# A change to a kernel

A Trainium2 kernel in raw Bass. Each change is traced through the code before it is run; then its result is given, and at the end why.

## The inputs

From the reference program:

~~~python
kernel_name = 'mk_seq_postln_d1_jaxref_r4_5dc73c'
_drawn_inputs = setup_inputs
def setup_inputs(seed: int=0):
    np.random.seed(seed)
    _w = jnp.asarray
    def _L0_attn_setup():
        import jax, jax.numpy as jnp
        import numpy as np
        B, L, D = (8, 1024, 256)
        key = jax.random.key(seed)
        k1, k2, k3, k4, k5 = jax.random.split(key, 5)
        s = 1.0 / np.sqrt(D)
        return {'x': jax.random.normal(k1, (B, L, D), dtype=jnp.float32), 'Wg': jax.random.uniform(k2, (1, D), dtype=jnp.float32, minval=-s, maxval=s), 'bg': jax.random.uniform(k3, (1,), dtype=jnp.float32, minval=-s, maxval=s), 'Wout': jax.random.uniform(k4, (D, D), dtype=jnp.float32, minval=-s, maxval=s), 'bout': jax.random.uniform(k5, (D,), dtype=jnp.float32, minval=-s, maxval=s)}
    _L0_attn_in = _L0_attn_setup()
    def _L0_ffn_setup():
        import jax, jax.numpy as jnp
        import numpy as np
        DIM = 256
        def _reference_tuple_inner(x, W_r, W_k, W_v, mu_r, mu_k):
            B, T, C = x.shape
            x_prev = jnp.concatenate([jnp.zeros((B, 1, C), x.dtype), x[:, :-1, :]], axis=1)
            xr = mu_r * x + (1.0 - mu_r) * x_prev
            xk = mu_k * x + (1.0 - mu_k) * x_prev
            r = jax.nn.sigmoid(jnp.einsum('btc,dc->btd', xr, W_r))
            k = jnp.einsum('btc,dc->btd', xk, W_k)
            k_act = jnp.square(jax.nn.relu(k))
            out = r * jnp.einsum('btc,dc->btd', k_act, W_v)
            new_state = x[:, -1, :]
            return (out, new_state)
        key = jax.random.key(seed)
        ks = jax.random.split(key, 6)
        B, T, C = (8, 512, DIM)
        x = jax.random.normal(ks[0], (B, T, C), dtype=jnp.float32)
        s = 1.0 / np.sqrt(C)
        W_r = jax.random.uniform(ks[1], (C, C), jnp.float32, -s, s)
        W_k = jax.random.uniform(ks[2], (C, C), jnp.float32, -s, s)
        W_v = jax.random.uniform(ks[3], (C, C), jnp.float32, -s, s)
        mu_r = jax.random.uniform(ks[4], (C,), jnp.float32)
        mu_k = jax.random.uniform(ks[5], (C,), jnp.float32)
        return {'x': x, 'W_r': W_r, 'W_k': W_k, 'W_v': W_v, 'mu_r': mu_r, 'mu_k': mu_k}
    _L0_ffn_in = _L0_ffn_setup()
    _d = {'L0_attn_x': _L0_attn_in['x'], 'L0_attn_Wg': _L0_attn_in['Wg'], 'L0_attn_bg': _L0_attn_in['bg'], 'L0_attn_Wout': _L0_attn_in['Wout'], 'L0_attn_bout': _L0_attn_in['bout'], 'L0_ffn_W_r': _L0_ffn_in['W_r'], 'L0_ffn_W_k': _L0_ffn_in['W_k'], 'L0_ffn_W_v': _L0_ffn_in['W_v'], 'L0_ffn_mu_r': _L0_ffn_in['mu_r'], 'L0_ffn_mu_k': _L0_ffn_in['mu_k']}
    _x0 = _d['L0_attn_x']
    _d['L0_attn_x'] = jax.random.normal(jax.random.fold_in(jax.random.key(seed), 1), (2, 2048, 256), dtype=_x0.dtype)
    del _x0
    return _d
def setup_inputs(seed=0):
    import zlib
    import numpy as np
    out = dict(_drawn_inputs(seed))
    spreads = {}
    factors = {'L0_ffn_W_r': 3.084, 'L0_ffn_mu_r': 6.452}
    for name, (base, spread) in spreads.items():
        noise = np.random.default_rng([zlib.crc32(name.encode()), seed]).standard_normal(out[name].shape)
        drawn = base * np.exp(spread * noise) if base else spread * noise
        out[name] = jnp.asarray(drawn.astype(out[name].dtype))
    for name, factor in factors.items():
        out[name] = (out[name] * factor).astype(out[name].dtype)
    return out
~~~

## The kernel

This version passes the check below. Lines that stand in the diff are not repeated here, as marked.

~~~python
from contextlib import ExitStack
import concourse.bass as bass
from concourse import mybir
P = 128
GROUP = 512
TILES = GROUP // P
# ... lines 7 to 13 stand in the diff
    def after(self, n=1):
        return Step(self.j + (self.b + n) // 2, (self.b + n) % 2)
    def count(self, each=1, part=None):
        return (self.j * 2 + self.b) * each + (each if part is None else part)
def build(nc, x, Wg, bg, WoutT, bout, WrT, WkT, WvT, mus, out):
    B, T, C = x.shape
    HALVES = C // P
    STEPS = B * T // GROUP
    assert B == 2 and C == 2 * P and T % GROUP == 0 and STEPS >= 6
    x_steps = x.rearrange("b (j k p) c -> b j p k c", p=P, k=TILES)
    out_steps = out.rearrange("b (j k p) c -> b j p k c", p=P, k=TILES)
# ... lines 25 to 32 stand in the diff
            return ctx.enter_context(nc.semaphore(name))
        wout = sb("wout", [P, HALVES, C])
        wk = sb("wk", [P, HALVES, C])
# ... lines 36 to 42 stand in the diff
        ident = sb("ident", [P, P])
        minus_half = sb("minus_half", [P, TILES])
        minus_one = sb("minus_one", [P, TILES])
        eps = sb("eps", [P, TILES])
# ... lines 47 to 53 stand in the diff
        hidden = [sb(f"hidden{b}", [P, HALVES, GROUP]) for b in range(2)]
        y_tok = [sb(f"y_tok{b}", [P, TILES, C]) for b in range(2)]
        shifted = [sb(f"shifted{b}", [P, 2, HALVES, GROUP + 1]) for b in range(2)]
        out_tok = [sb(f"out_tok{b}", [P, TILES, C]) for b in range(2)]
        dot_terms = sb("dot_terms", [P, 2, TILES, C])
        z1 = sb("z1", [P, TILES, C])
        z2 = sb("z2", [P, TILES, C])
        stats = sb("stats", [P, 2, TILES, 6])
# ... lines 62 to 69 stand in the diff
        pair_gx_attn = [psum(f"pair_gx_attn{h}", [P, GROUP]) for h in range(2)]
# ... lines 71 to 76 stand in the diff
        s_mu = sem("s_mu")
        s_wk = sem("s_wk")
        s_wr = sem("s_wr")
        s_wv = sem("s_wv")
        s_ident = sem("s_ident")
# ... lines 82 to 96 stand in the diff
        s_mom1 = sem("s_mom1")
        s_ln1 = sem("s_ln1")
        s_y = sem("s_y")
        s_yT = sem("s_yT")
        s_carry = sem("s_carry")
        s_shift = sem("s_shift")
        s_mix_k = sem("s_mix_k")
        s_mix_r = sem("s_mix_r")
# ... lines 105 to 110 stand in the diff
        s_rv = sem("s_rv")
        s_z2 = sem("s_z2")
        s_st2 = sem("s_st2")
        s_mom2 = sem("s_mom2")
# ... lines 115 to 150 stand in the diff
            gp.memset(ident[:, :], 0.0).then_inc(s_const, 1)
            pool.wait_ge(s_const, 1)
            gp.affine_select(out=ident[:, :], in_=ident[:, :], compare_op=ALU.not_equal, fill=1.0, base=0,
                             pattern=[[-1, P]], channel_multiplier=1).then_inc(s_ident, 1)
# ... lines 155 to 169 stand in the diff
                gp.tensor_tensor(norm[:, n, 1, :], moments[:, n, :, 0], minus_one[:, :], ALU.mult).then_inc(s_small, 1)
                pool.wait_ge(s_small, step.count(4, 2))
# ... lines 172 to 227 stand in the diff
                act.wait_ge(s_gate, step.count())
                sc.activation(gate[b][:, 2, :], gate[b][:, 1, :], ACT.Identity, scale=-1.0, bias=1.0).then_inc(s_one_minus, 1)
                for k in range(TILES):
                    last = sc.activation(gated_x[b][:, k, :], x_tok[b][:, k, :], ACT.Copy, scale=gate[b][:, 1, k:k + 1])
                last.then_inc(s_gx, 1)
# ... lines 233 to 245 stand in the diff
                for h in range(HALVES):
                    act.wait_ge(s_yT, step.count(2, h + 1))
                    for n in range(2):
# ... lines 249 to 296 stand in the diff
                last.then_inc(s_dot, 1)
# ... lines 298 to 306 stand in the diff
                                         hidden[b][:, h, GROUP - 1:GROUP], ALU.mult, ALU.add).then_inc(s_scan, 1)
            def tile_stats(n, z, s_ready, s_st, s_mom, step):
                for k in range(TILES):
                    if k % 2 == 0:
                        dve.wait_ge(s_ready, step.count(2, k // 2 + 1))
                    last = v.bn_stats(stats[:, n, k, :], z[:, k, :])
                last.then_inc(s_st, 1)
                dve.wait_ge(s_st, step.count())
                v.tensor_copy(settled_dve[:, :], stats[:, n, 0, 0:1])
# ... lines 316 to 327 stand in the diff
                        dve.wait_ge(s_shift, step.count(2, h + 1))
                        v.scalar_tensor_tensor(out=mixed[:, n, h, :], in0=pair_yT_r[h][:, :], scalar=mu[:, n, h:h + 1],
                                               in1=shifted[step.b][:, n, h, 0:GROUP], op0=ALU.mult,
                                               op1=ALU.add).then_inc(s_mix, 1)
            def gate_v(step):
                for h in range(2):
                    dve.wait_ge(s_v, step.count(2, h + 1))
                    dve.wait_ge(s_sig, step.count(2, h + 1))
                    v.tensor_tensor(pair(rv, h), pair_k_v[h][:, :], pair(r_gate, h), ALU.mult).then_inc(s_rv, 1)
# ... lines 337 to 350 stand in the diff
            dve.wait_ge(s_gate_w, 32)
            gate_dot(Step(0, 0))
# ... lines 353 to 384 stand in the diff
                                           gated_x[b][:, k, h * P:(h + 1) * P], ident[:, :])
                    last.then_inc(s_gx_t, 1)
            def token_product(banks, lhs, w, s_done):
                for h in range(2):
                    for k in (2 * h, 2 * h + 1):
                        for c in range(HALVES):
# ... lines 391 to 402 stand in the diff
                        last = t.transpose(pair_yT_r[h][:, k * P:(k + 1) * P],
                                           y_tok[step.b][:, k, h * P:(h + 1) * P], ident[:, :])
# ... lines 405 to 411 stand in the diff
                        last = t.matmul(pair_k_v[h][:, :], wk[:, c, h * P:(h + 1) * P], mixed[:, 0, c, :],
                                        start=(c == 0), stop=(c == HALVES - 1))
                    last.then_inc(s_k, 1)
            def r_product(step):
# ... lines 416 to 445 stand in the diff
    import concourse.bacc as bacc
    from concourse.bass_utils import run_bass_kernel_spmd
    nc = bacc.Bacc("TRN2", target_bir_lowering=False, num_devices=1)
    arrays = {
        "x": L0_attn_x, "Wg": L0_attn_Wg, "bg": L0_attn_bg, "WoutT": np.transpose(L0_attn_Wout), "bout": L0_attn_bout,
        "WrT": np.transpose(L0_ffn_W_r), "WkT": np.transpose(L0_ffn_W_k), "WvT": np.transpose(L0_ffn_W_v),
        "mus": np.transpose(np.stack([L0_ffn_mu_k, L0_ffn_mu_r]).reshape(2, -1, P), (2, 0, 1)),
    }
    arrays = {n: np.ascontiguousarray(a) for n, a in arrays.items()}
    ins = [nc.dram_tensor(n, a.shape, mybir.dt.from_np(a.dtype), kind="ExternalInput").ap() for n, a in arrays.items()]
    out = nc.dram_tensor("out", arrays["x"].shape, F32, kind="ExternalOutput").ap()
    build(nc, *ins, out)
    ran = run_bass_kernel_spmd(nc, [arrays], core_ids=[0])
    return ran.results[0]["out"]
~~~

## The check

Each version is built for the chip and then run in the instruction-level simulator with its race detector on. The run must end, and the outputs must be finite and agree with the reference within bounds. A version can fail by a data race, a semaphore race, a deadlock, NaN or inf, wrong values, a read of memory that it has not written, or a refusal by the build. The simulator fills memory that was never written with NaN and refuses most reads of bytes that still belong to an earlier tile.

## Change 1, to the kernel above

~~~diff
--- before.py
+++ after.py
@@ -7,7 +7,10 @@
 ALU = mybir.AluOpType
 ACT = mybir.ActivationFunctionType
 F32 = mybir.dt.float32
+F32R = mybir.dt.float32r
 EPS = 1e-5
+LO_ROW = 32
+WARM_UP = 16
 class Step:
     def __init__(self, j, b):
         self.j, self.b = j, b
@@ -25,8 +28,8 @@
     def rows(w):
         return w.rearrange("(h p) n -> p h n", p=P)
     with ExitStack() as ctx:
-        def sb(name, shape):
-            return ctx.enter_context(nc.sbuf_tensor(name, shape, F32))
+        def sb(name, shape, dtype=F32):
+            return ctx.enter_context(nc.sbuf_tensor(name, shape, dtype))
         def psum(name, shape):
             return ctx.enter_context(nc.psum_tensor(name, shape, F32))
         def sem(name):
@@ -36,7 +39,14 @@
         wr = sb("wr", [P, HALVES, C])
         wv = sb("wv", [P, HALVES, C])
         wg_rows = sb("wg_rows", [P, C])
-        bout_rows = sb("bout_rows", [P, 2, C])
+        wout_hi = sb("wout_hi", [P, HALVES, C], F32R)
+        wout_lo = sb("wout_lo", [P, HALVES, C], F32R)
+        wv_hi = sb("wv_hi", [P, HALVES, C], F32R)
+        wv_lo = sb("wv_lo", [P, HALVES, C], F32R)
+        bout_row = sb("bout_row", [P, C])
+        bout_parts = sb("bout_parts", [P, C], F32R)
+        bout_hi = sb("bout_hi", [P, C], F32R)
+        ones = sb("ones", [P, P], F32R)
         bg_col = sb("bg_col", [P, 1])
         mu = sb("mu", [P, 2, HALVES])
         one_minus_mu = sb("one_minus_mu", [P, 2, HALVES])
@@ -47,7 +57,6 @@
         settled_pool = sb("settled_pool", [P, 1])
         settled_dve = sb("settled_dve", [P, 1])
         x_tok = [sb(f"x_tok{b}", [P, TILES, C]) for b in range(2)]
-        x_bias = [sb(f"x_bias{b}", [P, TILES, C]) for b in range(2)]
         gated_x = [sb(f"gated_x{b}", [P, TILES, C]) for b in range(2)]
         gate = [sb(f"gate{b}", [P, 3, TILES]) for b in range(2)]
         decay = [sb(f"decay{b}", [P, GROUP]) for b in range(2)]
@@ -62,8 +71,12 @@
         moments = sb("moments", [P, 2, TILES, 2])
         norm = sb("norm", [P, 2, 4, TILES])
         mixed = sb("mixed", [P, 2, HALVES, GROUP])
+        hidden_hi = [sb(f"hidden_hi{b}", [P, HALVES, GROUP], F32R) for b in range(2)]
+        hidden_lo = [sb(f"hidden_lo{b}", [P, HALVES, GROUP], F32R) for b in range(2)]
         relu_k = sb("relu_k", [P, HALVES, GROUP])
         k_act = sb("k_act", [P, HALVES, GROUP])
+        k_hi = sb("k_hi", [P, HALVES, GROUP], F32R)
+        k_lo = sb("k_lo", [P, HALVES, GROUP], F32R)
         r_gate = sb("r_gate", [P, TILES, C])
         rv = sb("rv", [P, TILES, C])
         pair_yT_r = [psum(f"pair_yT_r{h}", [P, GROUP]) for h in range(2)]
@@ -71,6 +84,7 @@
         pair_k_v = [psum(f"pair_k_v{h}", [P, GROUP]) for h in range(2)]
         decay_ps = [psum(f"decay_ps{b}", [P, GROUP]) for b in range(2)]
         s_x = [sem(f"s_x{b}") for b in range(2)]
+        s_x_first = [sem(f"s_x_first{k}") for k in range(TILES)]
         s_gate_w = sem("s_gate_w")
         s_bout = sem("s_bout")
         s_wout = sem("s_wout")
@@ -82,15 +96,23 @@
         s_const = sem("s_const")
         s_zeros = sem("s_zeros")
         s_omm = sem("s_omm")
+        s_bias_zero = sem("s_bias_zero")
+        s_bias_hi = sem("s_bias_hi")
+        s_bias = sem("s_bias")
+        s_wout_hi = sem("s_wout_hi")
+        s_wout_lo = sem("s_wout_lo")
+        s_wv_hi = sem("s_wv_hi")
+        s_wv_lo = sem("s_wv_lo")
         s_dot = sem("s_dot")
         s_gate = sem("s_gate")
         s_one_minus = sem("s_one_minus")
         s_gx = sem("s_gx")
-        s_xb = sem("s_xb")
         s_decay_t = sem("s_decay_t")
         s_gx_t = sem("s_gx_t")
         s_decay = sem("s_decay")
         s_scan = sem("s_scan")
+        s_hidden_hi = sem("s_hidden_hi")
+        s_hidden_lo = sem("s_hidden_lo")
         s_attn = sem("s_attn")
         s_z1 = sem("s_z1")
         s_st1 = sem("s_st1")
@@ -105,6 +127,8 @@
         s_k = sem("s_k")
         s_relu = sem("s_relu")
         s_kact = sem("s_kact")
+        s_k_hi = sem("s_k_hi")
+        s_k_lo = sem("s_k_lo")
         s_r = sem("s_r")
         s_sig = sem("s_sig")
         s_v = sem("s_v")
@@ -115,36 +139,47 @@
         s_ln2 = sem("s_ln2")
         s_out = sem("s_out")
         s_stored = [sem(f"s_stored{b}") for b in range(2)]
+        def starts(step, before):
+            return isinstance(step.j, int) and 2 * step.j + step.b < before
+        def all_steps(engine, body):
+            body(Step(0, 0), STEPS - 1)
+            with engine.Fori(0, STEPS // 2 - 2) as i:
+                body(Step(i, 1), 2)
+                body(Step(i, 1).after(1), 2)
+            for n in range(STEPS - 3, STEPS):
+                body(Step(n // 2, n % 2), STEPS - 1 - n)
+        def flat(t):
+            return t[:, :, :].rearrange("p k c -> p (k c)")
         def pair(t, h):
             return t[:, 2 * h:2 * h + 2, :].rearrange("p k c -> p (k c)")
         block = ctx.enter_context(nc.Block())
         @block.sync
         def _(sp):
             def load(step):
-                if not (isinstance(step.j, int) and step.j == 0):
-                    before = step.after(-2)
-                    sp.wait_ge(s_dot, before.count())
-                    sp.wait_ge(s_gx, before.count())
-                    sp.wait_ge(s_xb, before.count())
+                if not starts(step, 2):
+                    sp.wait_ge(s_dot, step.after(-2).count())
+                    sp.wait_ge(s_gx, step.after(-2).count())
+                    sp.wait_ge(s_z1, step.after(-2).count(2))
                 sp.dma_start(x_tok[step.b][:, :, :], x_steps[step.b, step.j]).then_inc(s_x[step.b], 16)
             def store(step):
                 sp.wait_ge(s_out, step.count())
                 sp.dma_start(out_steps[step.b, step.j], out_tok[step.b][:, :, :]).then_inc(s_stored[step.b], 16)
-            load(Step(0, 0))
+            def body(step, to_come):
+                if to_come >= 2:
+                    load(step.after(2))
+                if not starts(step, 1):
+                    store(step.after(-1))
+            for b in range(2):
+                sp.sem_inc(s_stored[b], 16)
+            for k in range(TILES):
+                sp.dma_start(x_tok[0][:, k, :], x_steps[0, 0][:, k, :]).then_inc(s_x_first[k], 16)
             load(Step(0, 1))
-            sp.dma_start(wout[:, :, :], rows(WoutT)).then_inc(s_wout, 16)
             sp.dma_start(wk[:, :, :], rows(WkT)).then_inc(s_wk, 16)
-            load(Step(1, 0))
-            with sp.Fori(0, STEPS // 2 - 2) as i:
-                for b in range(2):
-                    load(Step(i, b).after(3))
-                    store(Step(i, b))
-            load(Step(STEPS // 2 - 1, 1))
-            for j in (STEPS // 2 - 2, STEPS // 2 - 1):
-                for b in range(2):
-                    store(Step(j, b))
+            sp.dma_start(wv[:, :, :], rows(WvT)).then_inc(s_wv, 16)
+            all_steps(sp, body)
+            store(Step(STEPS // 2 - 1, 1))
             for b in range(2):
-                sp.wait_ge(s_stored[b], 16 * (STEPS // 2))
+                sp.wait_ge(s_stored[b], 16 * (STEPS // 2 + 1))
         @block.gpsimd
         def _(pool):
             gp = nc.gpsimd
@@ -155,15 +190,11 @@
             for tile, value in ((minus_half, -0.5), (minus_one, -1.0), (eps, EPS)):
                 gp.memset(tile[:, :], value).then_inc(s_const, 1)
             pool.wait_ge(s_const, 4)
-            def residual_bias(step):
-                b = step.b
-                pool.wait_ge(s_x[b], (step.j + 1) * 16)
-                if not (isinstance(step.j, int) and step.j == 0):
-                    pool.wait_ge(s_z1, step.after(-2).count(2))
-                for h in range(2):
-                    last = gp.tensor_tensor(pair(x_bias[b], h), pair(x_tok[b], h),
-                                            bout_rows[:, :, :].rearrange("p k c -> p (k c)"), ALU.add)
-                last.then_inc(s_xb, 1)
+            def split_hidden(step):
+                for h in range(HALVES):
+                    pool.wait_ge(s_hidden_hi, step.count(2, h + 1))
+                    gp.tensor_tensor(hidden_lo[step.b][:, h, :], hidden[step.b][:, h, :], hidden_hi[step.b][:, h, :].bitcast(F32),
+                                     ALU.subtract).then_inc(s_hidden_lo, 1)
             def scale_and_offset(n, s_small, s_moments, step):
                 pool.wait_ge(s_moments, step.count())
                 gp.tensor_tensor(norm[:, n, 0, :], moments[:, n, :, 1], eps[:, :], ALU.add).then_inc(s_small, 1)
@@ -172,56 +203,56 @@
                 gp.tensor_tensor(norm[:, n, 2, :], norm[:, n, 0, :], minus_half[:, :], ALU.pow).then_inc(s_small, 1)
                 pool.wait_ge(s_small, step.count(4, 3))
                 gp.tensor_tensor(norm[:, n, 3, :], norm[:, n, 1, :], norm[:, n, 2, :], ALU.mult).then_inc(s_small, 1)
-                pool.wait_ge(s_small, step.count(4, 4))
-                gp.tensor_tensor(settled_pool[:, :], norm[:, n, 3, 0:1], norm[:, n, 2, 0:1], ALU.mult)
-            def norm1(step):
-                scale_and_offset(0, s_ln1, s_mom1, step)
-                for k in range(TILES):
-                    gp.tensor_scalar(y_tok[step.b][:, k, :], z1[:, k, :], norm[:, 0, 2, k:k + 1],
-                                     norm[:, 0, 3, k:k + 1], ALU.mult, ALU.add).then_inc(s_y, 1)
             def residual2(step):
-                pool.wait_ge(s_out, step.after(-1).count())
+                if not starts(step, 1):
+                    pool.wait_ge(s_out, step.after(-1).count())
                 for h in range(2):
                     pool.wait_ge(s_rv, step.count(2, h + 1))
                     gp.tensor_tensor(pair(z2, h), pair(rv, h), pair(y_tok[step.b], h), ALU.add).then_inc(s_z2, 1)
             def norm2(step):
-                if not (isinstance(step.j, int) and step.j == 0):
-                    pool.wait_ge(s_stored[step.b], step.j * 16)
-                scale_and_offset(1, s_ln2, s_mom2, step)
+                if not starts(step, 2):
+                    pool.wait_ge(s_stored[step.b], step.j * 16 + 16)
+                pool.wait_ge(s_ln2, step.count(4, 4))
+                gp.tensor_tensor(settled_pool[:, :], norm[:, 1, 3, 0:1], norm[:, 1, 2, 0:1], ALU.mult)
                 for k in range(TILES):
                     last = gp.tensor_scalar(out_tok[step.b][:, k, :], z2[:, k, :], norm[:, 1, 2, k:k + 1],
                                             norm[:, 1, 3, k:k + 1], ALU.mult, ALU.add)
                 last.then_inc(s_out, 1)
             def body(step, to_come):
-                if to_come >= 2:
-                    residual_bias(step.after(2))
                 if to_come >= 1:
-                    norm1(step.after(1))
+                    scale_and_offset(0, s_ln1, s_mom1, step.after(1))
+                if to_come >= 2:
+                    split_hidden(step.after(2))
+                if not starts(step, 1):
+                    scale_and_offset(1, s_ln2, s_mom2, step.after(-1))
+                    norm2(step.after(-1))
                 residual2(step)
-                norm2(step)
-            pool.wait_ge(s_bout, 32)
-            residual_bias(Step(0, 0))
-            residual_bias(Step(0, 1))
-            norm1(Step(0, 0))
-            with pool.Fori(0, STEPS // 2 - 1) as i:
-                for b in range(2):
-                    body(Step(i, b), 2)
-            for b in range(2):
-                body(Step(STEPS // 2 - 1, b), 1 - b)
+            pool.wait_ge(s_wout_hi, 1)
+            gp.tensor_tensor(flat(wout_lo), flat(wout), flat(wout_hi).bitcast(F32), ALU.subtract).then_inc(s_wout_lo, 1)
+            split_hidden(Step(0, 0))
+            scale_and_offset(0, s_ln1, s_mom1, Step(0, 0))
+            split_hidden(Step(0, 1))
+            pool.wait_ge(s_wv_hi, 1)
+            gp.tensor_tensor(flat(wv_lo), flat(wv), flat(wv_hi).bitcast(F32), ALU.subtract).then_inc(s_wv_lo, 1)
+            all_steps(pool, body)
+            last_step = Step(STEPS // 2 - 1, 1)
+            scale_and_offset(1, s_ln2, s_mom2, last_step)
+            norm2(last_step)
         @block.scalar
         def _(act):
             sc = nc.scalar
             act.dma_start(wg_rows[:, :], Wg.to_broadcast([P, C])).then_inc(s_gate_w, 16)
             act.dma_start(bg_col[:, :], bg.rearrange("(a n) -> a n", a=1).to_broadcast([P, 1])).then_inc(s_gate_w, 16)
-            for h in range(2):
-                act.dma_start(bout_rows[:, h, :], bout.rearrange("(a n) -> a n", a=1).to_broadcast([P, C])).then_inc(s_bout, 16)
+            act.dma_start(wout[:, :, :], rows(WoutT)).then_inc(s_wout, 16)
+            for row in (0, LO_ROW):
+                act.dma_start(bout_row[row:row + 1, :], bout.rearrange("(a n) -> a n", a=1)).then_inc(s_bout, 16)
             act.dma_start(mu[:, :, :], mus).then_inc(s_mu, 16)
             act.dma_start(wr[:, :, :], rows(WrT)).then_inc(s_wr, 16)
-            act.dma_start(wv[:, :, :], rows(WvT)).then_inc(s_wv, 16)
+            sc.preload_act_table(ACT.Sigmoid)
             def gate_and_gated_x(step):
                 b = step.b
                 act.wait_ge(s_dot, step.count())
-                if not (isinstance(step.j, int) and step.j == 0):
+                if not starts(step, 2):
                     act.wait_ge(s_decay_t, step.after(-2).count())
                     act.wait_ge(s_gx_t, step.after(-2).count(2))
                 sc.activation(gate[b][:, 1, :], gate[b][:, 0, :], ACT.Sigmoid, bias=bg_col[:, 0:1]).then_inc(s_gate, 1)
@@ -233,13 +264,13 @@
             def copy_decay(step):
                 b = step.b
                 act.wait_ge(s_decay_t, step.count())
-                if not (isinstance(step.j, int) and step.j == 0):
+                if not starts(step, 2):
                     act.wait_ge(s_scan, step.after(-2).count(2))
                 sc.activation(decay[b][:, :], decay_ps[b][:, :], ACT.Copy).then_inc(s_decay, 1)
             def shift(step):
                 b = step.b
                 w = shifted[b]
-                if not (isinstance(step.j, int) and step.j == 0):
+                if not starts(step, 2):
                     act.wait_ge(s_mix_r, step.after(-2).count(2))
                 sc.activation(w[:, :, :, 0:1], w[:, :, :, GROUP:GROUP + 1], ACT.Copy).then_inc(s_carry, 1)
                 act.wait_ge(s_carry, step.count())
@@ -249,48 +280,66 @@
                         last = sc.activation(w[:, n, h, 1:GROUP + 1], pair_yT_r[h][:, :], ACT.Copy,
                                              scale=one_minus_mu[:, n, h:h + 1])
                     last.then_inc(s_shift, 1)
-            def relu_squared(step):
-                for h in range(HALVES):
-                    act.wait_ge(s_k, step.count(2, h + 1))
-                    sc.activation(relu_k[:, h, :], pair_k_v[h][:, :], ACT.Relu).then_inc(s_relu, 1)
-                for h in range(HALVES):
-                    act.wait_ge(s_relu, step.count(2, h + 1))
-                    sc.activation(k_act[:, h, :], relu_k[:, h, :], ACT.Square).then_inc(s_kact, 1)
+            def hidden_high(step):
+                for h in range(HALVES):
+                    act.wait_ge(s_scan, step.count(2, h + 1))
+                    sc.activation(hidden_hi[step.b][:, h, :], hidden[step.b][:, h, :], ACT.Copy).then_inc(s_hidden_hi, 1)
+            def norm1(step):
+                act.wait_ge(s_ln1, step.count(4))
+                for k in range(TILES):
+                    sc.activation(y_tok[step.b][:, k, :], z1[:, k, :], ACT.Identity, scale=norm[:, 0, 2, k:k + 1],
+                                  bias=norm[:, 0, 3, k:k + 1]).then_inc(s_y, 1)
+            def relu_squared(step, h):
+                act.wait_ge(s_k, step.count(2, h + 1))
+                sc.activation(relu_k[:, h, :], pair_k_v[h][:, :], ACT.Relu).then_inc(s_relu, 1)
+                act.wait_ge(s_relu, step.count(2, h + 1))
+                sc.activation(k_act[:, h, :], relu_k[:, h, :], ACT.Square).then_inc(s_kact, 1)
+                act.wait_ge(s_kact, step.count(2, h + 1))
+                sc.activation(k_hi[:, h, :], k_act[:, h, :], ACT.Copy).then_inc(s_k_hi, 1)
             def r_sigmoid(step):
                 for h in range(2):
                     act.wait_ge(s_r, step.count(2, h + 1))
                     sc.activation(pair(r_gate, h), pair_yT_r[h][:, :], ACT.Sigmoid).then_inc(s_sig, 1)
             def body(step, to_come):
+                shift(step)
                 if to_come >= 2:
                     gate_and_gated_x(step.after(2))
-                relu_squared(step)
+                relu_squared(step, 0)
+                if to_come >= 2:
+                    copy_decay(step.after(2))
+                relu_squared(step, 1)
+                if to_come >= 2:
+                    hidden_high(step.after(2))
                 r_sigmoid(step)
-                if to_come >= 2:
-                    copy_decay(step.after(2))
                 if to_come >= 1:
-                    shift(step.after(1))
+                    norm1(step.after(1))
             act.wait_ge(s_gate_w, 32)
             gate_and_gated_x(Step(0, 0))
             copy_decay(Step(0, 0))
+            act.wait_ge(s_wout, 16)
+            sc.activation(flat(wout_hi), flat(wout), ACT.Copy).then_inc(s_wout_hi, 1)
             gate_and_gated_x(Step(0, 1))
             copy_decay(Step(0, 1))
+            hidden_high(Step(0, 0))
+            hidden_high(Step(0, 1))
+            act.wait_ge(s_wv, 16)
+            sc.activation(flat(wv_hi), flat(wv), ACT.Copy).then_inc(s_wv_hi, 1)
+            norm1(Step(0, 0))
             act.wait_ge(s_omm, 1)
             act.wait_ge(s_zeros, 4)
-            shift(Step(0, 0))
-            with act.Fori(0, STEPS // 2 - 1) as i:
-                for b in range(2):
-                    body(Step(i, b), 2)
-            for b in range(2):
-                body(Step(STEPS // 2 - 1, b), 1 - b)
+            all_steps(act, body)
         @block.vector
         def _(dve):
             v = nc.vector
             def gate_dot(step):
                 b = step.b
-                dve.wait_ge(s_x[b], (step.j + 1) * 16)
-                if not (isinstance(step.j, int) and step.j == 0):
+                if not starts(step, 1):
+                    dve.wait_ge(s_x[b], (step.j + b) * 16)
+                if not starts(step, 2):
                     dve.wait_ge(s_gate, step.after(-2).count())
                 for k in range(TILES):
+                    if starts(step, 1):
+                        dve.wait_ge(s_x_first[k], 16)
                     last = v.tensor_tensor_reduce(out=dot_terms[:, b, k, :], in0=x_tok[b][:, k, :], in1=wg_rows[:, :],
                                                   scale=1.0, scalar=0.0, op0=ALU.mult, op1=ALU.add,
                                                   accum_out=gate[b][:, 0, k:k + 1])
@@ -298,9 +347,10 @@
             def scan(step):
                 b = step.b
                 dve.wait_ge(s_decay, step.count())
-                if not (isinstance(step.j, int) and step.j == 0):
+                if not starts(step, 2):
                     dve.wait_ge(s_scan, step.after(-2).count(2))
-                    dve.wait_ge(s_attn, step.after(-2).count(2))
+                    dve.wait_ge(s_hidden_hi, step.after(-2).count(2))
+                    dve.wait_ge(s_hidden_lo, step.after(-2).count(2))
                 for h in range(HALVES):
                     dve.wait_ge(s_gx_t, step.count(2, h + 1))
                     v.tensor_tensor_scan(hidden[b][:, h, :], decay[b][:, :], pair_gx_attn[h][:, :],
@@ -316,12 +366,13 @@
                 for k in range(TILES):
                     last = v.bn_aggr(moments[:, n, k, :], stats[:, n, k, :])
                 last.then_inc(s_mom, 1)
-            def residual1(step):
-                dve.wait_ge(s_xb, step.count())
+            def residual1(step, banks=pair_gx_attn):
                 for h in range(2):
                     dve.wait_ge(s_attn, step.count(2, h + 1))
-                    v.tensor_tensor(pair(z1, h), pair_gx_attn[h][:, :], pair(x_bias[step.b], h), ALU.add).then_inc(s_z1, 1)
-                tile_stats(0, z1, s_z1, s_st1, s_mom1, step)
+                    v.tensor_tensor(pair(z1, h), banks[h][:, :], pair(x_tok[step.b], h), ALU.add).then_inc(s_z1, 1)
+            def split_k(step, h):
+                dve.wait_ge(s_k_hi, step.count(2, h + 1))
+                v.tensor_tensor(k_lo[:, h, :], k_act[:, h, :], k_hi[:, h, :].bitcast(F32), ALU.subtract).then_inc(s_k_lo, 1)
             def mix(step):
                 for n, s_mix in ((0, s_mix_k), (1, s_mix_r)):
                     for h in range(HALVES):
@@ -337,14 +388,19 @@
             def body(step, to_come):
                 if to_come >= 2:
                     gate_dot(step.after(2))
+                mix(step)
                 if to_come >= 1:
                     residual1(step.after(1))
+                    tile_stats(0, z1, s_z1, s_st1, s_mom1, step.after(1))
+                split_k(step, 0)
                 if to_come >= 2:
                     scan(step.after(2))
+                split_k(step, 1)
+                if not starts(step, 1):
+                    tile_stats(1, z2, s_z2, s_st2, s_mom2, step.after(-1))
                 gate_v(step)
-                if to_come >= 1:
-                    mix(step.after(1))
-                tile_stats(1, z2, s_z2, s_st2, s_mom2, step)
+            v.memset(bout_parts[:, :].bitcast(F32), 0.0).then_inc(s_bias_zero, 1)
+            v.memset(ones[:, :].bitcast(F32), 1.0).then_inc(s_bias_zero, 1)
             for b in range(2):
                 v.memset(hidden[b][:, :, GROUP - 1:GROUP], 0.0).then_inc(s_zeros, 1)
                 v.memset(shifted[b][:, :, :, GROUP:GROUP + 1], 0.0).then_inc(s_zeros, 1)
@@ -353,32 +409,37 @@
             gate_dot(Step(0, 1))
             dve.wait_ge(s_mu, 16)
             v.tensor_scalar(one_minus_mu[:, :, :], mu[:, :, :], -1.0, 1.0, ALU.mult, ALU.add).then_inc(s_omm, 1)
-            dve.wait_ge(s_omm, 1)
+            dve.wait_ge(s_bout, 16 * 2)
+            dve.wait_ge(s_bias_zero, 2)
+            v.tensor_copy(bout_parts[0:1, :], bout_row[0:1, :]).then_inc(s_bias, 1)
+            v.tensor_copy(bout_hi[LO_ROW:LO_ROW + 1, :], bout_row[LO_ROW:LO_ROW + 1, :]).then_inc(s_bias_hi, 1)
+            dve.wait_ge(s_bias_hi, 1)
+            v.tensor_tensor(bout_parts[LO_ROW:LO_ROW + 1, :], bout_row[LO_ROW:LO_ROW + 1, :],
+                            bout_hi[LO_ROW:LO_ROW + 1, :].bitcast(F32), ALU.subtract).then_inc(s_bias, 1)
             dve.wait_ge(s_zeros, 4)
             scan(Step(0, 0))
-            residual1(Step(0, 0))
             scan(Step(0, 1))
-            mix(Step(0, 0))
-            with dve.Fori(0, STEPS // 2 - 1) as i:
-                for b in range(2):
-                    body(Step(i, b), 2)
-            for b in range(2):
-                body(Step(STEPS // 2 - 1, b), 1 - b)
+            residual1(Step(0, 0), pair_k_v)
+            tile_stats(0, z1, s_z1, s_st1, s_mom1, Step(0, 0))
+            all_steps(dve, body)
+            tile_stats(1, z2, s_z2, s_st2, s_mom2, Step(STEPS // 2 - 1, 1))
         @block.tensor
         def _(pe):
             t = nc.tensor
             def transpose_gated(step):
                 b = step.b
                 pe.wait_ge(s_one_minus, step.count())
-                if not (isinstance(step.j, int) and step.j == 0):
+                if not starts(step, 2):
                     pe.wait_ge(s_decay, step.after(-2).count())
                 for k in range(TILES):
                     last = t.transpose(decay_ps[b][:, k * P:(k + 1) * P],
                                        gate[b][:, 2, k:k + 1].to_broadcast([P, P]), ident[:, :])
                 last.then_inc(s_decay_t, 1)
                 pe.wait_ge(s_gx, step.count())
-                if not (isinstance(step.j, int) and step.j == 0 and b == 0):
+                if not starts(step, 2):
                     pe.wait_ge(s_z1, step.after(-1).count(2))
+                if not starts(step, 1) and starts(step, 2):
+                    pe.wait_ge(s_scan, 2)
                 for h in range(HALVES):
                     for k in range(TILES):
                         last = t.transpose(pair_gx_attn[h][:, k * P:(k + 1) * P],
@@ -391,12 +452,24 @@
                             last = t.matmul(banks[h][:, (k % 2) * C:(k % 2 + 1) * C], lhs[:, c, k * P:(k + 1) * P],
                                             w[:, c, :], start=(c == 0), stop=(c == HALVES - 1))
                     last.then_inc(s_done, 1)
-            def attn(step):
-                pe.wait_ge(s_scan, step.count(2))
-                token_product(pair_gx_attn, hidden[step.b], wout, s_attn)
+            def split_token_product(banks, x_hi, x_lo, w_hi, w_lo, s_done, bias=False):
+                for h in range(2):
+                    for k in (2 * h, 2 * h + 1):
+                        columns = banks[h][:, (k % 2) * C:(k % 2 + 1) * C]
+                        if bias:
+                            t.matmul(columns, ones[:, :], bout_parts[:, :], start=True, stop=False)
+                        for n, (x_part, w_part, c) in enumerate(
+                                [(x, w, c) for c in range(HALVES) for x, w in ((x_lo, w_hi), (x_hi, w_lo), (x_hi, w_hi))]):
+                            last = t.matmul(columns, x_part[:, c, k * P:(k + 1) * P], w_part[:, c, :],
+                                            start=(n == 0 and not bias), stop=(n == 3 * HALVES - 1))
+                    last.then_inc(s_done, 1)
+            def attn(step, banks=pair_gx_attn):
+                pe.wait_ge(s_hidden_hi, step.count(2))
+                pe.wait_ge(s_hidden_lo, step.count(2))
+                split_token_product(banks, hidden_hi[step.b], hidden_lo[step.b], wout_hi, wout_lo, s_attn, bias=True)
             def transpose_y(step):
                 pe.wait_ge(s_y, step.count(4))
-                if not (isinstance(step.j, int) and step.j == 0 and step.b == 0):
+                if not starts(step, 1):
                     pe.wait_ge(s_sig, step.after(-1).count(2))
                 for h in range(HALVES):
                     for k in range(TILES):
@@ -405,7 +478,7 @@
                     last.then_inc(s_yT, 1)
             def k_product(step):
                 pe.wait_ge(s_mix_k, step.count(2))
-                if not (isinstance(step.j, int) and step.j == 0 and step.b == 0):
+                if not starts(step, 1):
                     pe.wait_ge(s_rv, step.after(-1).count(2))
                 for h in range(HALVES):
                     for c in range(HALVES):
@@ -416,30 +489,32 @@
                 pe.wait_ge(s_mix_r, step.count(2))
                 token_product(pair_yT_r, mixed[:, 1], wr, s_r)
             def v_product(step):
-                pe.wait_ge(s_kact, step.count(2))
-                token_product(pair_k_v, k_act, wv, s_v)
+                pe.wait_ge(s_k_hi, step.count(2))
+                pe.wait_ge(s_k_lo, step.count(2))
+                split_token_product(pair_k_v, k_hi, k_lo, wv_hi, wv_lo, s_v)
             def body(step, to_come):
                 transpose_y(step)
                 if to_come >= 1:
                     attn(step.after(1))
                 k_product(step)
+                if to_come >= 2:
+                    transpose_gated(step.after(2))
                 r_product(step)
-                if to_come >= 2:
-                    transpose_gated(step.after(2))
                 v_product(step)
             pe.wait_ge(s_ident, 1)
+            for _ in range(WARM_UP):
+                t.matmul(pair_k_v[0][:, 0:P], ident[:, :], ident[:, :], start=True, stop=True)
             transpose_gated(Step(0, 0))
-            pe.wait_ge(s_wout, 16)
-            attn(Step(0, 0))
+            pe.wait_ge(s_wout_hi, 1)
+            pe.wait_ge(s_wout_lo, 1)
+            pe.wait_ge(s_bias, 2)
             transpose_gated(Step(0, 1))
+            attn(Step(0, 0), pair_k_v)
             pe.wait_ge(s_wk, 16)
             pe.wait_ge(s_wr, 16)
-            pe.wait_ge(s_wv, 16)
-            with pe.Fori(0, STEPS // 2 - 1) as i:
-                for b in range(2):
-                    body(Step(i, b), 2)
-            for b in range(2):
-                body(Step(STEPS // 2 - 1, b), 1 - b)
+            pe.wait_ge(s_wv_hi, 1)
+            pe.wait_ge(s_wv_lo, 1)
+            all_steps(pe, body)
 def kernel(L0_attn_x, L0_attn_Wg, L0_attn_bg, L0_attn_Wout, L0_attn_bout, L0_ffn_W_r, L0_ffn_W_k, L0_ffn_W_v,
            L0_ffn_mu_r, L0_ffn_mu_k):
     import numpy as np
~~~

### Trace

1. Hunks in order.
- Constants `F32R`, `LO_ROW`, `WARM_UP`; `sb` takes a dtype.
- `bout_rows` and `x_bias` go. High and low fp32r copies of wout, wv, hidden and k_act appear, with `bout_row`, `bout_parts`, `bout_hi`, `ones`.
- Semaphores: `s_xb` goes; `s_x_first`, `s_bias*`, `s_wout_*`, `s_wv_*`, `s_hidden_*`, `s_k_*` come.
- `all_steps` peels step 0 and the last three.
- Sync: step 0 loads by tile; `s_stored` is seeded with 16.
- Pool: splits, both offset chains, norm2 one step late.
- Scalar: high parts, and norm1 moved here.
- Vector: bias parts, `split_k`, late stats of z2.
- Tensor: three-part products, warm-up, attn(0) in `pair_k_v`.

2. Does `all_steps` visit every step once? STEPS = 2·2048/512 = 8. Step 0 is concrete; Fori has i = 0, 1 and gives steps 1, 2 and 3, 4; the tail gives 5, 6, 7 with to_come 2, 1, 0. Loads of step+2 reach 7 in body 5. Stores of step−1 reach 6, and `store(Step(STEPS // 2 - 1, 1))` is 7. Complete.

3. Symbolic steps never satisfy `starts`, so the first trip needs care. Body 1 calls `norm2(Step(i,0))`, which waits `s_stored[0] >= i*16+16`, that is 16. No store of batch 0 can precede it, and `sp.sem_inc(s_stored[b], 16)` supplies it. Step 2 needs 32: seed plus store 0. The end waits 16·5 = 80: seed plus four stores. `shift(Step(i,1))` at i = 0 waits `s_mix_r` for ((−1)·2+1)·2+2 = 0, harmless. The Trainium skill's DMA page wants a DMA semaphore to be 0 at first DMA use; the seed departs from that advice. By counting, though, no value is ambiguous, since each wait needs all increments issued so far on that semaphore.

4. Input counts. `s_x[0]` no longer counts step 0. `(step.j + b) * 16` gives 16 for step 2 and 16 for step 1, 32 for step 3. Step 0 waits each `s_x_first[k]` before its tile. ACT reads x_tok behind `s_gate`, itself behind `s_dot`; residual1 is on the engine that waited. Reload of step+2 waits `s_dot`, `s_gx` and `s_z1` of the step, covering all three readers.

5. Bias. `bout_row` is written in rows 0 and 32; the vector engine waits `s_bout` 32 and `s_bias_zero` 2, then writes row 0, `bout_hi` row 32, and after `s_bias_hi` row 32 of `bout_parts`. Both inputs of the subtraction start at partition 32. ones.T @ bout_parts sums 128 rows, of which only 0 and 32 are non-zero: hi + lo = bout. PE waits `s_bias` 2. Values agree.

6. Accumulation. With bias, the first matmul has start, and n = 0 does not; without it, n = 0 starts. The two column halves of a bank run one after the other, and the first is finished when the second's start clears the bits. Six products per column leave out only lo·lo, which is tiny.

7. Does any bank get written while read? Step 1's transposes overwrite `pair_gx_attn` after `pe.wait_ge(s_scan, 2)`. attn(0) lands in `pair_k_v`, the warm-up's bank, on the same queue. k_product(0) overwrites it behind `s_mix_k`, which descends from shift, `s_yT`, `s_y`, `s_ln1`, `s_mom1`, `s_z1` of step 0. attn(1) follows `s_hidden_hi` 4, so scan(1) has read. Transposes of step 2 wait `s_z1` 4. v_product waits `s_k_hi` 2 per step, past both relu reads.

8. Reuse of the split buffers. hidden[b] is rewritten by scan(s+2) only after both `s_hidden_hi` and `s_hidden_lo` of s. hidden_hi and hidden_lo of s+2 come after scan(s+2), which waits `s_gx_t`; those transposes wait `s_z1` of s+1, hence after attn(s). k_act at s is written after `s_k`(s), which follows `s_rv`(s−1), `s_v`(s−1) and `s_k_lo`(s−1). Closed.

9. norm1 now runs on ACT. Does y_tok[b] for step s+1 overwrite what residual2(s−1) on Pool still reads? ACT waits `s_ln1` of s+1, whose fourth increment is queued on Pool after residual2(s−1), and each core takes Pool instructions in order; the increment needs all eight cores. The skill's GPSIMD page warns of different cores' partitions, but here each core is behind its own share. transpose_y(s−1) is far earlier on PE. z1 for s+1 follows mix(s), behind four `s_y` of s.

10. rv is rewritten by gate_v(s); `tile_stats(1, ...)` of s−1 just before waits both halves of `s_z2`(s−1). z2 is rewritten after `s_out`(s−1). norm[:, 1] of s follows z2(s), thus norm2(s−1). The settling instruction moved to norm2 with its wait on `s_ln2`; ACT's scalars of norm1 have a cross-engine wait.

11. Cycle hunt, one body s. PE: transpose_y, attn(s+1), k, transposes(s+2), r, v. Vector: dot, mix, z1(s+1) and its stats, split_k 0, scan(s+2), split_k 1, stats2(s−1), gate_v. ACT's hidden_high needs that scan, which needs only `s_k_hi` of half 0 ahead of it. r_sigmoid follows r, norm1 follows Pool's first chain. Pool's split waits ACT; its second chain waits stats2(s−1), whose z2 was made in Pool's previous body. v waits split_k 1. No cycle.

12. Prologue. ACT splits wout between step 0 and step 1 gating; PE waits `s_wout_lo` after transposing step 0, Pool makes it before its hidden splits. Pool's first offset chain needs attn(0), which needs only split_hidden(0), already ahead. wv_hi precedes norm1(0); wv_lo precedes the loop. It runs through.

13. Space and operands. The printed tensors come to roughly 146 KiB of 208; PSUM stays at eight banks. Matmul pairs are fp32r on both sides. Pool touches only SBUF. `ones` and the zero rows are written through `bitcast(F32)` while the products read F32R; 0 and 1 are exact, but whether the builder wants an fp32r producer the Trainium skill does not say.

14. Weighing. No ordering or value fault was found. The riskiest new access is ACT's write of y_tok against Pool's residual2, closed by `act.wait_ge(s_ln1, step.count(4))`. What remains open is the seeded DMA semaphore and the bitcast memsets. The forecast is a pass.

Verdict before the run: it passes the check (chance of passing: 75 in 100).

### Result

The version passed the check.

## Why change 1 passed

A near version failed with a data race:

~~~text
RaceCondition: Single-core race (core 0)
WRITE(hidden_hi) without proper synchronization with prior op READ(hidden_hi) which is Pool instruction #12, but this WRITE is only synchronized with Pool instructions through #11.
Prior Instruction I-152 :  PL TensorTensor wait:S[s_hidden_hi]>=1 out=[dt.float32r@hidden_lo_set:[[1024, 128], [1, 512]]] in=[dt.float32@hidden0_set:[[1024, 128], [1, 512]], dt.float32@hidden_hi_set:[[1024, 128], [1, 512]]] op=AluOpType.subtract  update:S[s_hidden_lo]++1
[cut]
~~~

From that version to this one (the hunks that bear on the fault; 4 others are left out):

~~~diff
--- before.py
+++ after.py
@@ -72,6 +72,6 @@
         norm = sb("norm", [P, 2, 4, TILES])
         mixed = sb("mixed", [P, 2, HALVES, GROUP])
-        hidden_hi = sb("hidden_hi", [P, HALVES, GROUP], F32R)
-        hidden_lo = sb("hidden_lo", [P, HALVES, GROUP], F32R)
+        hidden_hi = [sb(f"hidden_hi{b}", [P, HALVES, GROUP], F32R) for b in range(2)]
+        hidden_lo = [sb(f"hidden_lo{b}", [P, HALVES, GROUP], F32R) for b in range(2)]
         relu_k = sb("relu_k", [P, HALVES, GROUP])
         k_act = sb("k_act", [P, HALVES, GROUP])
@@ -194,5 +194,5 @@
                 for h in range(HALVES):
                     pool.wait_ge(s_hidden_hi, step.count(2, h + 1))
-                    gp.tensor_tensor(hidden_lo[:, h, :], hidden[step.b][:, h, :], hidden_hi[:, h, :].bitcast(F32),
+                    gp.tensor_tensor(hidden_lo[step.b][:, h, :], hidden[step.b][:, h, :], hidden_hi[step.b][:, h, :].bitcast(F32),
                                      ALU.subtract).then_inc(s_hidden_lo, 1)
             def scale_and_offset(n, s_small, s_moments, step):
@@ -285,5 +284,5 @@
                 for h in range(HALVES):
                     act.wait_ge(s_scan, step.count(2, h + 1))
-                    sc.activation(hidden_hi[:, h, :], hidden[step.b][:, h, :], ACT.Copy).then_inc(s_hidden_hi, 1)
+                    sc.activation(hidden_hi[step.b][:, h, :], hidden[step.b][:, h, :], ACT.Copy).then_inc(s_hidden_hi, 1)
             def norm1(step):
                 act.wait_ge(s_ln1, step.count(4))
@@ -456,19 +455,17 @@
             def split_token_product(banks, x_hi, x_lo, w_hi, w_lo, s_done, bias=False):
                 for h in range(2):
-                    if bias:
-                        t.matmul(banks[h][:, :], ones[:, :], flat(bout_parts), start=True, stop=False)
                     for k in (2 * h, 2 * h + 1):
                         columns = banks[h][:, (k % 2) * C:(k % 2 + 1) * C]
+                        if bias:
+                            t.matmul(columns, ones[:, :], bout_parts[:, :], start=True, stop=False)
                         for n, (x_part, w_part, c) in enumerate(
                                 [(x, w, c) for c in range(HALVES) for x, w in ((x_lo, w_hi), (x_hi, w_lo), (x_hi, w_hi))]):
-                            final = n == 3 * HALVES - 1
                             last = t.matmul(columns, x_part[:, c, k * P:(k + 1) * P], w_part[:, c, :],
-                                            start=(n == 0 and not bias), stop=final and (k % 2 == 1 or not bias),
-                                            skip_group_check=bias)
+                                            start=(n == 0 and not bias), stop=(n == 3 * HALVES - 1))
                     last.then_inc(s_done, 1)
             def attn(step, banks=pair_gx_attn):
                 pe.wait_ge(s_hidden_hi, step.count(2))
                 pe.wait_ge(s_hidden_lo, step.count(2))
-                split_token_product(banks, hidden_hi, hidden_lo, wout_hi, wout_lo, s_attn, bias=True)
+                split_token_product(banks, hidden_hi[step.b], hidden_lo[step.b], wout_hi, wout_lo, s_attn, bias=True)
             def transpose_y(step):
                 pe.wait_ge(s_y, step.count(4))
~~~

The easiest place to break is the prologue, where ACT issues `hidden_high(Step(0, 0))` and then `hidden_high(Step(0, 1))`. The second waits only on `s_scan`; nothing on that path waits for Pool's split of step 0.

The near version had one `hidden_hi`. Its message names a Pool subtract reading `hidden_hi` beside `hidden0`, waiting `s_hidden_hi` at 1: half 0 of step 0's split. A later write of `hidden_hi` was ordered only through Pool #11, while this read is #12. The writer is cut off; it is likely ACT's copy for step 1.

Here `hidden_hi` and `hidden_lo` are lists indexed by `step.b`, so step 1 writes other bytes. The next writer of `hidden_hi[0]` is step 2. It waits on `s_scan` of scan(2), which waits `dve.wait_ge(s_hidden_lo, step.after(-2).count(2))`, that is 2, so Pool has finished step 0. The tensor engine's read is covered too: scan(2) waits `s_gx_t`, and those transposes wait `s_z1` at 4, behind both attn products.

The rule, from the message and code, is that an overwrite must be ordered, directly or through a chain of waits or drains, after the completion of each earlier reader on another engine.

The trace in hindsight. The forecast was right. Step 8 decided it: it orders the split buffers through scan(s+2), `s_hidden_lo` and `s_z1`, though step 14 ranks the `y_tok` write as riskiest.

Step 11 is false in "needs only `s_k_hi` of half 0 ahead of it": mix's `s_shift` and residual1's `s_attn` also stand ahead, and scan waits `s_gx_t`, `s_decay` and the hidden semaphores.

Step 12 is false in "needs only split_hidden(0)": attn(0) also waits `s_hidden_hi` at 2, and ahead of it on the tensor queue stand `s_bias` at 2 and step 1's transposes with `s_scan` at 2. None of these creates a cycle.

Step 13 is too broad in "Matmul pairs are fp32r on both sides": that holds for the split products and the bias, while `k_product`, `r_product` and the warm-up take F32 on both sides.

For this check, the run settles the fp32r bitcast memsets and the seeded `s_stored`; on a chip both are not run.

To carry over. When a split copy is made on one engine and read on others for two steps issued back to back, check that the next write of the same buffer waits, directly or through other waits, on each reader's semaphore, prologue included, or that the steps use separate buffers.
